# Last layer-1 result tile computed, copied out and stored in column parts

A Trainium2 kernel in raw Bass, reviewed for correctness before it was run.

## The reference

~~~python
import numpy as np
import jax
import jax.numpy as jnp
def _softmax(x, axis=-1):
    return jax.nn.softmax(x, axis=axis)
def _gelu(x):
    return jax.nn.gelu(x, approximate=True)
def _silu(x):
    return jax.nn.silu(x)
def _sigmoid(x):
    return jax.nn.sigmoid(x)
def _layernorm(x, axis=-1, eps=1e-05):
    m = jnp.mean(x, axis=axis, keepdims=True)
    v = jnp.var(x, axis=axis, keepdims=True)
    return (x - m) / jnp.sqrt(v + eps)
def _scatter_add(tgt, idx, src, axis=0):
    return tgt.at[idx].add(src)
def _segment_sum(src, seg, n):
    return jax.ops.segment_sum(src, seg, n)
kernel_name = 'mk_cond_resid_d2_seqx_r4_52c477'
def setup_inputs(seed: int=0):
    np.random.seed(seed)
    _w = jnp.asarray
    def _rec_inputs():
        import jax
        import jax.numpy as jnp
        _rk = jax.random.key(seed)
        x = -0.000125 + 0.9999 * jax.random.normal(jax.random.fold_in(_rk, 1), (8, 256, 1024), jnp.float32)
        _lenS = 256 - jax.random.randint(jax.random.fold_in(_rk, 7), (8,), 0, max(1, 256 // 4) + 1, jnp.int32)
        _lenS2 = 256 - jax.random.randint(jax.random.fold_in(_rk, 8), (8,), 0, max(1, 256 // 4) + 1, jnp.int32)
        itok_B_0_7 = jax.random.randint(jax.random.fold_in(_rk, 11), (8,), 0, 8, jnp.int32)
        itok_B_0_15 = jax.random.randint(jax.random.fold_in(_rk, 12), (8,), 0, 16, jnp.int32)
        return (x, itok_B_0_7, itok_B_0_15)
    x, itok_B_0_7, itok_B_0_15 = _rec_inputs()
    def _L0_cond_setup():
        import jax, jax.numpy as jnp
        import numpy as np
        TOP_K = 2
        LANG_BIAS = 5.0
        SCALING = 32.0 / 16.0
        LANGUAGE_PAD_ID = -1
        key = jax.random.key(seed)
        ks = jax.random.split(key, 6)
        B, T, D, O, E, R = (4, 512, 1024, 1024, 8, 16)
        x = jax.random.normal(ks[0], (B, T, D), dtype=jnp.float32)
        language_ids = jax.random.randint(ks[1], (B,), 0, E).astype(jnp.int64)
        W = jax.random.normal(ks[2], (O, D), dtype=jnp.float32) * (1.0 / np.sqrt(D))
        Wr = jax.random.normal(ks[3], (E, D), dtype=jnp.float32) * (1.0 / np.sqrt(D))
        A = jax.random.normal(ks[4], (E, R, D), dtype=jnp.float32) * (1.0 / np.sqrt(D))
        Bm = jax.random.normal(ks[5], (O, R), dtype=jnp.float32) * 0.0
        Bm = jnp.broadcast_to(Bm, (E, O, R)) + jax.random.normal(ks[5], (E, O, R), dtype=jnp.float32) * 0.02
        return {'x': x, 'language_ids': language_ids, 'W': W, 'Wr': Wr, 'A': A, 'B': Bm}
    _L0_cond_all = _L0_cond_setup()
    _L0_cond_in = {k: v for k, v in _L0_cond_all.items() if k in ('W', 'Wr', 'A', 'B')}
    del _L0_cond_all
    def _L1_cond_setup():
        import jax, jax.numpy as jnp
        import numpy as np
        MAX_LORAS = 16
        IN, OUT = (1024, 1024)
        B, S = (8, 512)
        key = jax.random.key(seed)
        k1, k2, k3 = jax.random.split(key, 3)
        x = jax.random.normal(k1, (B, S, IN), dtype=jnp.float32)
        adapter_ids = jax.random.randint(k2, (B,), 0, MAX_LORAS)
        weight = jax.random.normal(k3, (MAX_LORAS, OUT, IN), dtype=jnp.float32) * 0.02
        return {'x': x, 'adapter_ids': adapter_ids, 'weight': weight}
    _L1_cond_all = _L1_cond_setup()
    _L1_cond_in = {k: v for k, v in _L1_cond_all.items() if k in ('weight',)}
    del _L1_cond_all
    return {'x': x, 'itok_B_0_7': itok_B_0_7, 'itok_B_0_15': itok_B_0_15, 'L0_cond_W': _L0_cond_in['W'], 'L0_cond_Wr': _L0_cond_in['Wr'], 'L0_cond_A': _L0_cond_in['A'], 'L0_cond_B': _L0_cond_in['B'], 'L1_cond_weight': _L1_cond_in['weight']}
def reference(x, itok_B_0_7, itok_B_0_15, L0_cond_W, L0_cond_Wr, L0_cond_A, L0_cond_B, L1_cond_weight):
    import jax
    import jax.numpy as jnp
    def _L0_cond_ref(x, language_ids, W, Wr, A, B):
        import jax, jax.numpy as jnp
        import numpy as np
        TOP_K = 2
        LANG_BIAS = 5.0
        SCALING = 32.0 / 16.0
        LANGUAGE_PAD_ID = -1
        base = jnp.einsum('btd,od->bto', x, W)
        E = Wr.shape[0]
        logits = jnp.einsum('btd,ed->bte', x.astype(jnp.float32), Wr.astype(jnp.float32))
        expert_targets = language_ids
        valid = expert_targets >= 0
        tgt = jnp.where(valid, expert_targets, 0)
        bias = jax.nn.one_hot(tgt, E, dtype=logits.dtype) * LANG_BIAS
        bias = jnp.where(valid[:, None], bias, 0.0)
        logits = logits + bias[:, None, :]
        topw, topi = jax.lax.top_k(logits, TOP_K)
        weights = jax.nn.softmax(topw, axis=-1)
        gates = jnp.sum(jax.nn.one_hot(topi, E, dtype=weights.dtype) * weights[..., None], axis=-2)
        gates = gates.astype(x.dtype)
        h = jnp.einsum('btd,erd->bter', x, A)
        lora_out = jnp.einsum('bter,bte,eor->bto', h, gates, B)
        return base + SCALING * lora_out
    def _L1_cond_ref(x, adapter_ids, weight):
        import jax, jax.numpy as jnp
        import numpy as np
        MAX_LORAS = 16
        IN, OUT = (1024, 1024)
        B, S = (8, 512)
        w = weight[adapter_ids]
        return jnp.einsum('bsi,boi->bso', x, w)
    x = x + _L0_cond_ref(x, itok_B_0_7, L0_cond_W, L0_cond_Wr, L0_cond_A, L0_cond_B)
    x = x + _L1_cond_ref(x, itok_B_0_15, L1_cond_weight)
    return x
_drawn_inputs = setup_inputs
def setup_inputs(seed=0):
    import zlib
    import numpy as np
    out = dict(_drawn_inputs(seed))
    spreads = {}
    factors = {'L0_cond_Wr': 4.977}
    for name, (base, spread) in spreads.items():
        noise = np.random.default_rng([zlib.crc32(name.encode()), seed]).standard_normal(out[name].shape)
        drawn = base * np.exp(spread * noise) if base else spread * noise
        out[name] = jnp.asarray(drawn.astype(out[name].dtype))
    for name, factor in factors.items():
        out[name] = (out[name] * factor).astype(out[name].dtype)
    return out
~~~

## The kernel before

This version passed the check below.

Parts that the change does not touch are left out, as marked.

~~~python
import concourse.bass as bass
from concourse import mybir
from contextlib import ExitStack
def cond_resid_kernel(nc, x, lang_ids, adapter_ids, w0, wr, a, b, w1, out):
    F32 = mybir.dt.float32
    F32R = mybir.dt.float32r
    I32 = mybir.dt.int32
    U32 = mybir.dt.uint32
    ALU = mybir.AluOpType
    ACT = mybir.ActivationFunctionType
    NB, T, D = x.shape
    E, R, _ = a.shape
    NA = w1.shape[0]
    P = 128
    Q = 4
    S = P // Q
    DQ = D // Q
    M = D // P
    HM = M // 2
    HALF = 512
    XT = HALF // P
    TT = T // P
    SPANS = NB * T // (2 * HALF)
    ER = E * R
    FC = ER + E
    LANG_BIAS = 5.0
    SCALING = 2.0
    GATE_STEPS = 10
    WARM = 44
    FILL = 12
    assert ER == P and M == 8 and T == 2 * P and SPANS == 2 and HALF == HM * P
    ORDER = (1, 2, 6, 7, 5, 4, 3)
    AT = {i: j for j, i in enumerate(ORDER)}
    QUARTERS = ("11", "22", "21", "12")
    ADDED = ("11", "22", "12")
# ... lines 36 to 42 left out
    GROUPS = 3
    NW1 = NB * M
    L1_OUTS = NB * 2 * TT
    OUTS = 4
    KEPT = 4
    RAW = 3
    RAW1 = 5
    EARLY = 9
    EARLY_TURNS = 8
    LOADS = ([("a",)] + [x_item(0, 0, t) for t in range(XT)] + [("w", m) for m in range(HM)] +
             [x_item(0, 1, t) for t in range(XT)] + [("w", m) for m in range(HM, M)] + [("b",)] +
             [x_item(1, h, t) for h in range(2) for t in range(XT)])
    N_LOADS = len(LOADS)
    SLOT = {item: k % RAW for k, item in enumerate(LOADS)}
    for n in range(NW1):
        SLOT["w1", n] = (N_LOADS + n) % RAW if n < EARLY else (n - EARLY + RAW) % RAW1
    ALL_LOADS = LOADS + [("w1", n) for n in range(NW1)]
    TURN_AT = {item: k for k, item in enumerate(ALL_LOADS)}
    FILLS, BEFORE = {}, {}
# ... lines 62 to 66 left out
    PIECES = [("xt", t) for t in range(XT)] + [("wt", r) for r in range(HM)]
# ... lines 68 to 74 left out
    PIECE_AT = {p: k for k, p in enumerate(PIECES)}
    RING = 8
    UNITS = []
# ... lines 78 to 83 left out
    UNIT_AT = {u: n for n, u in enumerate(UNITS)}
# ... lines 85 to 89 left out
    x1_kept = nc.dram_tensor("x1_kept", [NB, P, M, T], F32, kind="Internal").ap()
    ctx = ExitStack()
    with ctx:
        def sb(name, shape, dt=F32):
            return ctx.enter_context(nc.sbuf_tensor(name, shape, dt))
        def sem(name):
            return ctx.enter_context(nc.semaphore(name))
        OP = HM * HALF
        W_SHAPE, X_SHAPE, RING_SHAPE, B_SHAPE = [P, 10 * OP], [P, M, D], [P, RING, HALF], [P, 2, D]
        with nc.sbuf_tensor("weights_f32", W_SHAPE, F32) as weights_f, \
                nc.sbuf_tensor("turned_w_f32", X_SHAPE, F32) as turned_wf, \
                nc.sbuf_tensor("tokens_f32", X_SHAPE, F32) as tokens_f, \
                nc.sbuf_tensor("ring_f32", RING_SHAPE, F32) as ring_f, \
                nc.sbuf_tensor("lora_b_f32", B_SHAPE, F32) as lora_b_f, \
                nc.sbuf_tensor("lora_g_f32", B_SHAPE, F32) as lora_g_f:
# ... lines 105 to 107 left out
        lora_b, lora_g = sb("lora_b", B_SHAPE, F32R), sb("lora_g", B_SHAPE, F32R)
        sums13 = sb("sums13", [P, HM, HALF])
        sums2 = sb("sums2", [P, HM, HALF])
        bT_hi, bT_lo = (lora_b[:, low] for low in range(2))
        bd_hi, bd_lo = sb("bd_hi", [ER, HALF], F32R), sb("bd_lo", [ER, HALF], F32R)
        gT_hi, gT_lo = (lora_g[:, low].rearrange("p (h f) -> p h f", h=2) for low in range(2))
        fac = sb("fac", [P, M, ER + S])
# ... lines 115 to 123 left out
        GT = 2 * XT
# ... lines 125 to 133 left out
        banks = ctx.enter_context(nc.psum_tensor("banks", [P, 8, HALF], F32))
        PLACES = ("1h", "1l", "2h", "2l", "6l", "4h", "7h", "5h", "6h", "3h")
# ... lines 136 to 140 left out
        def quarter_w(i, r, of=turned_wf):
            return of[:, r + (HM if i in (4, 5) else 0), (HALF if i in (3, 4) else 0):][:, 0:HALF]
        def u_part(i, r, low):
            if low and i in (7, 5, 4, 3):
# ... lines 145 to 148 left out
        b_turned = weights_f[:, op_at("3h"):op_at("3h") + D]
        bd_sum = weights_f[:, op_at("3h") + D:op_at("3h") + D + HALF]
        def s2_sum(r):
            return sums2[:, r]
# ... lines 153 to 155 left out
        def half_x(h, t, last):
            return tokens_f[:, h * XT + t, last * HALF:(last + 1) * HALF]
        def own_place(i, k, of):
            h, m = {7: (1, k), 5: (0, k), 4: (0, HM + k), 3: (1, HM + k)}[i]
# ... lines 160 to 171 left out
        def sides(p):
            kind = p[0]
            if kind == "xt":
                t = p[1]
                cut = slice(t * P, (t + 1) * P)
                return (tokens_f[:, t].rearrange("p (m f) -> p m f", m=M), early_hi[:, :, cut], early_lo[:, :, cut])
            if kind == "wt":
# ... lines 179 to 236 left out
        bd_summed = sem("bd_summed")
        hi_done = sem("hi_done")
        lo_done = sem("lo_done")
        steps = sem("steps")
        featured = sem("featured")
        h_copied = sem("h_copied")
        gate_steps = sem("gate_steps")
        drop_ready = sem("drop_ready")
        second_ready = sem("second_ready")
        gated_ready = sem("gated_ready")
        gT_turned = sem("gT_turned")
        gT_hi_done = sem("gT_hi_done")
        gT_done = sem("gT_done")
        lora_done = sem("lora_done")
        p1_copied = sem("p1_copied")
        p1_added = sem("p1_added")
        u2_copied = sem("u2_copied")
        u3_copied = sem("u3_copied")
        summed_up = sem("summed_up")
        c21_copied = sem("c21_copied")
        kept = [sem(f"kept{s}") for s in range(KEPT)]
        x1_hi_done = sem("x1_hi_done")
        x1_ready = sem("x1_ready")
        x1_loaded = [sem(f"x1_loaded{s}") for s in range(2)]
        w1_hi_done = sem("w1_hi_done")
        w1_ready = sem("w1_ready")
        l1_ready = sem("l1_ready")
        l1_copied = sem("l1_copied")
        stored = [sem(f"stored{s}") for s in range(OUTS)]
        def quarter_at(s, quarter, r):
            return 16 * s + HM * QUARTERS.index(quarter) + r
        def added_at(s, quarter, r):
            return 12 * s + HM * ADDED.index(quarter) + r
        def featured_at(s, h, t):
            return GT * s + XT * h + t
        def w1_part(g, low):
            if g % GROUPS == 2:
                return turned_w[:, HM * low:HM * (low + 1)].rearrange("p s (m f) -> p (s m) f", m=2)
            at = 4 * OP * (g % GROUPS) + 2 * OP * low
            return weights[:, at:at + 2 * OP].rearrange("p (m f) -> p m f", m=M)
        def w1_dest(n, low):
            return w1_part(n // HM, low)[:, :, (n % HM) * P:(n % HM + 1) * P]
        W1_TURNS = 4
        TURN_SLOT = [n % 2 if n < EARLY_TURNS else (n - EARLY_TURNS + 2) % W1_TURNS for n in range(NW1)]
        TURN_BEFORE = [max((k for k in range(n) if TURN_SLOT[k] == TURN_SLOT[n]), default=None) for n in range(NW1)]
        def w1_turn(n):
            at = 8 * OP + TURN_SLOT[n] * D
            return weights_f[:, at:at + D]
        def x1_place(row, low, of=tokens):
            at = (row % 2) * XT + (0 if low else 2)
            return of[:, at:at + 2]
        def x1_landed(row):
            if row == 0:
                return x1_place(row, 1, tokens_f)
            if row == 1:
                return turned_wf[:, HM:HM + 2]
            return lora_g_f[:] if row % 2 == 0 else sums2[:].rearrange("p (s a) f -> p s (a f)", s=2)
        def x1_stays(row, j):
            return row in (4, 5) and j == 1 or row in (6, 7) and j == 0
        def x1_source(row, j):
            if not x1_stays(row, j):
                return x1_landed(row)[:, j].rearrange("p (m t) -> p m t", t=T)
            home = stage if j else lora_b_f
            return home[:].rearrange("p a (b n t) -> p (a b) n t", b=2, t=T)[:, :, row % 2]
        def x1_half(row, low, j):
            return x1_place(row, low)[:, j].rearrange("p (m t) -> p m t", t=T)
        def x1_part(row, low):
            return x1_place(row, low).rearrange("p s (m f) -> p (s m) f", m=HM)
        def raw_tile(slot):
            return raw[:, slot] if slot < RAW else ring_f[:, 2 * (slot - RAW):2 * (slot - RAW) + 2]\
                .rearrange("p s f -> p (s f)")
        def l1_bank(o):
            return banks[:, (o + 4) % 8, :]
        block = ctx.enter_context(nc.Block())
        @block.sync
        def _(sp):
            def fill(item, rows):
                s = SLOT[item]
                for c in range(Q):
                    sp.dma_start(raw_tile(s)[c * S:(c + 1) * S, :].rearrange("p (q j) -> p q j", q=Q),
                                 rows[:, :, c * DQ:(c + 1) * DQ]).then_inc(raw_loaded[s], 16)
            def load(item):
                if BEFORE[item]:
                    sp.wait_ge(transposed, TURN_AT[BEFORE[item]] + 1)
                if item[0] == "b":
                    for c in range(Q):
                        sp.dma_start(raw_tile(SLOT[item])[c * S:(c + 1) * S, :].rearrange("p (e f) -> p e f", e=E // Q),
                                     b_pairs[c]).then_inc(raw_loaded[SLOT[item]], 16)
                elif item[0] == "a":
                    fill(item, a_rows[:, :].rearrange("(q s) d -> s q d", s=S))
                elif item[0] == "x":
                    t0 = item[1] * 2 * HALF + item[2] * HALF + item[3] * P
                    fill(item, x_rows[t0:t0 + P, :].rearrange("(q s) d -> s q d", s=S))
                else:
                    fill(item, w0.rearrange("(q m s) d -> m s q d", m=M, s=S)[item[1]])
            def load_w1(n):
                item = ("w1", n)
                if BEFORE[item]:
                    sp.wait_ge(transposed, TURN_AT[BEFORE[item]] + 1)
                else:
                    sp.wait_ge(steps, product_end(1, 3))
                fill(item, w1_rows[bass.ds(ids[n // M] * D, D), :].rearrange("(q m s) d -> m s q d", m=M, s=S)[n % M])
            for item in LOADS:
                load(item)
            sp.wait_ge(adapters_loaded, 16)
            ids = [sp.value_load(adapters[0:1, r:r + 1], min_val=0, max_val=NA - 1) for r in range(NB)]
            for n in range(NW1):
                load_w1(n)
        @block.gpsimd
        def _(pool):
            nc.gpsimd.memset(wr_raw, 0.0).then_inc(wr_zeroed, 1)
            nc.gpsimd.memset(ident[:], 0.0).then_inc(consts, 1)
            nc.gpsimd.iota(iota_i[:], [[1, E]], base=0, channel_multiplier=0).then_inc(consts, 1)
            pool.wait_ge(consts, 1)
            nc.gpsimd.affine_select(out=ident[:], in_=ident[:], compare_op=ALU.not_equal, fill=1.0, base=0,
                                    pattern=[[-1, P]], channel_multiplier=1).then_inc(consts, 1)
            pool.wait_ge(consts, 3)
            def add_ones(item):
                m = item[1] % M
                spot = raw_tile(SLOT[item]).rearrange("p (q j) -> p q j", q=Q)[:, :, m * S:(m + 1) * S]
                pool.wait_ge(raw_loaded[SLOT[item]], FILLS[item] * (Q * 16))
                nc.gpsimd.tensor_tensor(spot, spot, ident[:].rearrange("p (q j) -> p q j", q=Q), ALU.add)\
                    .then_inc(ones_added, 1)
            def make_t1(t):
                pool.wait_ge(transposed, TURN_AT[x_item(0, 1, t)] + 1)
                pool.wait_ge(featured, featured_at(0, 0, t) + 1)
                if t == 0:
                    pool.wait_ge(lo_done, PIECE_AT["wt", HM - 1] + 1)
                else:
                    pool.wait_ge(t2_done, t)
                nc.gpsimd.tensor_tensor(half_x(0, t, 0), half_x(1, t, 0), half_x(0, t, 0), ALU.subtract)\
                    .then_inc(t1_done, 1)
            for m in range(HM):
                add_ones(("w", m))
            make_t1(0)
            make_t1(1)
            make_t1(2)
            add_ones(("w", HM))
            make_t1(3)
            for r in range(1, HM):
                add_ones(("w", HM + r))
            def make_s1(r):
                pool.wait_ge(gate_steps, GATE_STEPS)
# ... lines 380 to 386 left out
        def _(dve):
            def turn(item):
                src = raw_tile(SLOT[item])
                if item[0] == "w":
                    dve.wait_ge(ones_added, item[1] + 1)
                    dst = turned_wf[:, item[1]]
                else:
                    dve.wait_ge(raw_loaded[SLOT[item]], FILLS[item] * (Q * 16))
# ... lines 395 to 403 left out
                if item[0] == "x":
                    if item[1] == 1:
                        dve.wait_ge(steps, product_end(0, 3 if item[2] else 4))
                    dst = tokens_f[:, item[2] * XT + item[3]]
                nc.vector.transpose(dst.rearrange("p (m q s) -> p q m s", m=M, q=Q),
                                    src.rearrange("p (q m j) -> p q m j", q=Q, m=M)).then_inc(transposed, 1)
            def low(p):
# ... lines 411 to 428 left out
            def make_t2(s, k):
                if s == 0:
                    dve.wait_ge(t1_done, k + 1)
                    dst, b22, t1 = t2_early[:, :, k * P:(k + 1) * P], half_x(1, k, 1), half_x(0, k, 0)
                    b22, t1 = (v.rearrange("p (m f) -> p m f", m=HM) for v in (b22, t1))
                else:
                    dve.wait_ge(t1_done, 2 * XT)
                    dve.wait_ge(steps, k_end(*UNITS[UNIT_AT[1, 6, k, 1] - RING][0:3]))
                    dst, b22, t1 = unit(1, 6, k, 1, ring_f), quarter_x(1, HM + k), quarter_x(0, k)
                nc.vector.tensor_tensor(dst, b22, t1, ALU.subtract).then_inc(t2_done, 1)
            def make_t3(s, t):
                dve.wait_ge(featured, featured_at(s, 1, t) + 1)
# ... lines 441 to 451 left out
            def sum_bd():
                nc.vector.tensor_tensor(bd_sum, b_turned[:, 0:HALF], b_turned[:, HALF:D], ALU.subtract)\
                    .then_inc(bd_summed, 1)
            def make_s4(r):
# ... lines 456 to 511 left out
            def add_p1(s, r):
                dve.wait_ge(steps, product_end(s, 2, r))
                dve.wait_ge(p1_copied, HM * s + r + 1)
                nc.vector.tensor_tensor(sums13[:, r], side_bank(s, r), sums13[:, r], ALU.add).then_inc(p1_added, 1)
            def add_up(s, quarter, r):
                dve.wait_ge(lora_done, quarter_at(s, quarter, r) + 1)
# ... lines 518 to 524 left out
                if KEPT <= e < quarter_at(1, "12", 0):
                    dve.wait_ge(kept[e % KEPT], e // KEPT * 16)
                part = (sums2 if quarter == "12" else sums13)[:, r]
                nc.vector.tensor_tensor(kept_slot(e), side_bank(s, r), part, ALU.add).then_inc(summed_up, 1)
            def x1_low(row):
# ... lines 530 to 703 left out
        def _(act):
# ... lines 705 to 709 left out
            def high(p):
# ... lines 711 to 736 left out
                else:
# ... lines 738 to 751 left out
                    if i in (1, 2):
                        last = UNITS[UNIT_AT[s, i, k, 1] - RING]
                        act.wait_ge(steps, k_end(*last[0:3]))
                nc.scalar.activation(sides(p)[1], sides(p)[0], ACT.Copy).then_inc(hi_done, 1)
            def highs(kind, *which):
                for r in range(HM):
                    high((kind, *which, r))
            def copy_h(s, h):
# ... lines 760 to 763 left out
                nc.scalar.activation(h_all[:, h * XT:(h + 1) * XT, :].rearrange("p (k i) f -> p k (i f)", i=2),
                                     features_of(s, h), ACT.Copy).then_inc(h_copied, 1)
            def exponentials(s):
                act.wait_ge(drop_ready, s + 1)
                nc.scalar.activation(second[:], drop[:], ACT.Exp).then_inc(second_ready, 1)
            def gT_high(s):
                act.wait_ge(gT_turned, s + 1)
                if s:
                    act.wait_ge(lora_done, 16)
                nc.scalar.activation(gT_hi, gT_ps(s), ACT.Copy).then_inc(gT_hi_done, 1)
            def copy_p1(s, r):
                act.wait_ge(steps, product_end(s, 1, r))
                if s:
                    act.wait_ge(summed_up, added_at(0, "22", r) + 1)
                nc.scalar.activation(sums13[:, r], main_bank(s, r), ACT.Copy).then_inc(p1_copied, 1)
            def copy_u2(s, r):
                act.wait_ge(steps, product_end(s, 6, r))
                if s:
                    act.wait_ge(summed_up, added_at(0, "12", r) + 1)
                else:
                    act.wait_ge(s4_done, r + 1)
                    act.wait_ge(lo_done, PIECE_AT["u", 6, r] + 1)
                nc.scalar.activation(sums2[:, r], main_bank(s, r), ACT.Copy).then_inc(u2_copied, 1)
            def copy_u3(s, r):
                act.wait_ge(steps, product_end(s, 7, r))
                act.wait_ge(summed_up, added_at(s, "11", r) + 1)
                nc.scalar.activation(sums13[:, r], main_bank(s, r), ACT.Copy).then_inc(u3_copied, 1)
            def keep(s, quarter, r):
                e = quarter_at(s, quarter, r)
                m = r + (HM if quarter[0] == "2" else 0)
                row = s * (NB // 2) + (HALF // T if quarter[1] == "2" else 0)
                if quarter == "21":
                    act.wait_ge(c21_copied, HM * s + r + 1)
                else:
                    act.wait_ge(summed_up, added_at(s, quarter, r) + 1)
                act.dma_start(x1_kept[row:row + HALF // T, :, m, :].rearrange("n p t -> p n t"),
                              kept_slot(e).rearrange("p (n t) -> p n t", t=T)).then_inc(kept[e % KEPT], 16)
            def keep_all(s, quarter):
                for r in range(HM):
                    keep(s, quarter, r)
            def copy_c21(s, r):
                e = quarter_at(s, "21", r)
                act.wait_ge(lora_done, e + 1)
                act.wait_ge(kept[e % KEPT], e // KEPT * 16)
                nc.scalar.activation(kept_slot(e), main_bank(s, r), ACT.Copy).then_inc(c21_copied, 1)
            def load_x1(row):
                if row < 2:
                    act.wait_ge(steps, product_end(1, 4))
                elif row == 3:
                    act.wait_ge(summed_up, added_at(1, "12", HM - 1) + 1)
                elif row >= 4:
                    act.wait_ge(x1_ready, 2 * (row - 1))
                for slot in range(KEPT):
                    act.wait_ge(kept[slot], (HM if row < NB // 2 else HM + 2) * 16)
                if row < NB // 2:
                    act.dma_start(x1_landed(row).rearrange("p s f -> p (s f)"),
                                  x1_kept[row].rearrange("p m t -> p (m t)")).then_inc(x1_loaded[row % 2], 16)
                else:
                    j = 0 if x1_stays(row, 1) else 1
                    act.dma_start(x1_landed(row)[:, j], x1_kept[row, :, j * HM:(j + 1) * HM]
                                  .rearrange("p m t -> p (m t)")).then_inc(x1_loaded[row % 2], 16)
            def x1_high(row):
                act.wait_ge(x1_loaded[row % 2], (row // 2 + 1) * 16)
                if row == 1:
                    act.wait_ge(steps, product_end(1, 3))
                elif row >= 2:
                    act.wait_ge(l1_ready, (row - 1) * 2 * TT)
                if row == NB // 2:
                    act.wait_ge(c21_copied, 2 * HM)
                    act.wait_ge(summed_up, added_at(1, "12", HM - 1) + 1)
                for j in range(2):
                    nc.scalar.activation(x1_half(row, 0, j), x1_source(row, j), ACT.Copy).then_inc(x1_hi_done, 1)
            def high_w1(n):
                g = n // HM
                act.wait_ge(transposed, TURN_AT["w1", n] + 1)
                if g < GROUPS:
                    act.wait_ge(steps, product_end(1, (2, 4, 3)[g]))
                else:
                    act.wait_ge(l1_ready, (g - GROUPS + 1) * TT)
                nc.scalar.activation(w1_dest(n, 0), w1_turn(n).rearrange("p (m f) -> p m f", m=M), ACT.Copy)\
                    .then_inc(w1_hi_done, 1)
            def put_out(o):
                row, half, t = o // (2 * TT), o // TT % 2, o % TT
                s = o % OUTS
                act.wait_ge(l1_ready, o + 1)
                if o < OUTS:
                    act.wait_ge(summed_up, added_at(1, "22", HM - 1) + 1)
                else:
                    act.wait_ge(stored[s], o // OUTS * 16)
                nc.scalar.activation(sums13[:, s].rearrange("p (q k s) -> p q k s", q=Q, k=HM),
                                     l1_bank(o).rearrange("p (k q s) -> p q k s", q=Q, k=HM),
                                     ACT.Copy).then_inc(l1_copied, 1)
                act.wait_ge(l1_copied, o + 1)
                dst = out_rows[row * T + t * P:row * T + (t + 1) * P, :]\
                    .rearrange("p (q h f) -> h p q f", q=Q, h=2)[half]
                act.dma_start(dst, sums13[:, s].rearrange("p (q f) -> p q f", q=Q)).then_inc(stored[s], 16)
            for t in range(XT):
                high(("xt", t))
            high(("wt", 0))
            high(("wt", 1))
            high(("wt", 2))
            copy_h(0, 0)
            high(("wt", 3))
            copy_p1(0, 0)
            copy_p1(0, 1)
            high(("x", 0, 6, 0))
            high(("x", 0, 6, 1))
            copy_p1(0, 2)
            high(("x", 0, 6, 2))
            copy_p1(0, 3)
            high(("x", 0, 6, 3))
            copy_h(0, 1)
            highs("u", 6)
            highs("u", 7)
            highs("x", 0, 7)
            exponentials(0)
            for r in range(HM):
                copy_u2(0, r)
            high(("b",))
            gT_high(0)
            def span(s):
                if s == 0:
                    highs("u", 5)
                highs("x", s, 5)
                for r in range(HM):
                    copy_u3(s, r)
                keep_all(s, "11")
                if s:
                    for n in range(4):
                        high_w1(n)
                else:
                    high(("bd",))
                    highs("u", 4)
                highs("x", s, 4)
                keep_all(s, "22")
                if s == 0:
                    highs("u", 3)
                highs("x", s, 3)
                if s:
                    load_x1(0)
                    load_x1(1)
                    high_w1(4)
                    high_w1(5)
                for r in range(HM):
                    copy_c21(s, r)
                if s == 0:
                    keep_all(s, "21")
                else:
                    high_w1(6)
                    high_w1(7)
                    x1_high(0)
            span(0)
            highs("x", 1, 1)
            keep_all(0, "12")
            copy_h(1, 0)
            copy_h(1, 1)
            exponentials(1)
            highs("x", 1, 2)
            for r in range(HM):
                copy_p1(1, r)
            highs("x", 1, 6)
            highs("x", 1, 7)
            for r in range(HM):
                copy_u2(1, r)
            gT_high(1)
            span(1)
            x1_high(1)
            high_w1(8)
            load_x1(3)
            high_w1(9)
            for o in range(L1_OUTS):
                for n in range(M + 2 + 2 * o, M + 2 + 2 * o + 2):
                    if n < NW1:
                        high_w1(n)
                put_out(o)
                row, last = o // (2 * TT), o % (2 * TT)
                if o == 0:
                    load_x1(2)
                elif last == 0 and row + 3 < NB:
                    load_x1(row + 3)
                elif last == 2 * TT - 1 and row + 2 < NB:
                    x1_high(row + 2)
            for s in range(OUTS):
                act.wait_ge(stored[s], L1_OUTS // OUTS * 16)
        @block.tensor
        def _(pe):
            pe.wait_ge(consts, 3)
            for _ in range(WARM):
                nc.tensor.matmul(banks[:, 0, 0:P], ident[:], ident[:], start=True, stop=True)
            def features(s, h):
                if s == 0 and h == 0:
                    pe.wait_ge(fac_done, 1)
                for t in range(XT):
                    if s and t % 2 == 0:
                        pe.wait_ge(c21_copied, 2 * h + t // 2 + 1)
                    pe.wait_ge(transposed, TURN_AT[x_item(s, h, t)] + 1)
                    xT = tokens_f[:, h * XT + t].rearrange("p (m f) -> p m f", m=M)
                    ps = banks[:, feature_bank(s, h, t), (t % 2) * FC:(t % 2 + 1) * FC]
                    for m in range(M):
                        mm = nc.tensor.matmul(ps, xT[:, m, :], fac[:, m, 0:FC], start=m == 0, stop=m == M - 1)
                    mm.then_inc(featured, 1)
            def step(s, i, k, r, bank, first):
                ps = bank.rearrange("p (t f) -> p t f", t=XT)
                u_hi, u_lo = (u_part(i, r, low)[:, k * P:(k + 1) * P] for low in range(2))
                x_hi, x_lo = x_part(s, i, k, 0), x_part(s, i, k, 1)
                nc.tensor.matmul(ps, u_hi, x_hi, start=first and k == 0, stop=False, skip_group_check=True)
                nc.tensor.matmul(ps, u_hi, x_lo, start=False, stop=False, skip_group_check=True)
                nc.tensor.matmul(ps, u_lo, x_hi, start=False, stop=k == HM - 1, skip_group_check=True)\
                    .then_inc(steps, 1)
            def lora(s, quarter, r):
                m = r + (HM if quarter[0] == "2" else 0)
                half = 1 if quarter[1] == "2" else 0
                ps = main_bank(s, r) if quarter == "21" else side_bank(s, r)
                c = slice(m * P, (m + 1) * P)
                b_hi, b_lo = (bd_hi[:, c], bd_lo[:, c]) if quarter == "12" else (bT_hi[:, c], bT_lo[:, c])
                nc.tensor.matmul(ps, b_hi, gT_hi[:, half, :], start=quarter == "11", stop=False, skip_group_check=True)
                nc.tensor.matmul(ps, b_hi, gT_lo[:, half, :], start=False, stop=False, skip_group_check=True)
                nc.tensor.matmul(ps, b_lo, gT_hi[:, half, :], start=False, stop=True,
                                 skip_group_check=True).then_inc(lora_done, 1)
            def turn_gated(s):
                pe.wait_ge(gate_steps, (s + 1) * GATE_STEPS)
                pe.wait_ge(p1_added, HM * s + 2)
                for j in range(GT):
                    turn_g = nc.tensor.transpose(gT_ps(s)[:, j // XT, (j % XT) * P:(j % XT + 1) * P],
                                                 h_all[:, j, 0:ER], ident[:])
                turn_g.then_inc(gT_turned, 1)
            def whole_piece(s, i, k):
                pe.wait_ge(lo_done, PIECE_AT["x", s, i, HM - 1 if (s, i) == (0, 6) else k] + 1)
                if s == 0 and k == 0:
                    pe.wait_ge(lo_done, PIECE_AT["u", i, HM - 1] + 1)
            def first_products():
                for r in range(HM):
                    pe.wait_ge(lo_done, PIECE_AT["wt", r] + 1)
                    for k in range(HM):
                        step(0, 1, k, r, main_bank(0, r), True)
                features(0, 1)
                for r in range(HM):
                    pe.wait_ge(h_copied, 1 + r // 2)
                    for k in range(HM):
                        step(0, 2, k, r, side_bank(0, r), True)
            def product(s, i, wait_bank, first, bank, ks=range(HM)):
                for k in ks:
                    whole_piece(s, i, k)
                    for r in range(HM):
                        if k == 0:
                            wait_bank(r)
                        step(s, i, k, r, bank(s, r), first)
            def span(s):
                product(s, 6, lambda r: pe.wait_ge(p1_copied, HM * s + r + 1), False, main_bank)
                product(s, 7, lambda r: pe.wait_ge(u2_copied, HM * s + r + 1), False, main_bank, range(2))
                turn_gated(s)
                product(s, 7, None, False, main_bank, range(2, HM))
                pe.wait_ge(gT_done, s + 1)
                pe.wait_ge(lo_done, PIECE_AT["b",] + 1)
                for r in range(HM):
                    pe.wait_ge(p1_added, HM * s + r + 1)
                    lora(s, "11", r)
                product(s, 5, lambda r: pe.wait_ge(summed_up, added_at(s, "11", r) + 1), True, side_bank)
                for r in range(HM):
                    lora(s, "22", r)
                product(s, 4, lambda r: pe.wait_ge(u3_copied, HM * s + r + 1), False, main_bank)
                for r in range(HM):
                    lora(s, "21", r)
                product(s, 3, lambda r: pe.wait_ge(summed_up, added_at(s, "22", r) + 1), False, side_bank)
                pe.wait_ge(lo_done, PIECE_AT["bd",] + 1)
                for r in range(HM):
                    lora(s, "12", r)
            features(0, 0)
            for _ in range(FILL):
                nc.tensor.matmul(banks[:, 0, 0:P], ident[:], ident[:], start=True, stop=True)
            first_products()
            span(0)
            features(1, 0)
            features(1, 1)
            product(1, 1, lambda r: pe.wait_ge(summed_up, added_at(0, "12", r) + 1), True, main_bank)
            product(1, 2, lambda r: pe.wait_ge(h_copied, 3 + r // 2), True, side_bank)
            span(1)
            for row in range(NB):
                pe.wait_ge(x1_ready, 2 * (row + 1))
                for j in range(2):
                    g = 2 * row + j
                    pe.wait_ge(w1_ready, (g + 1) * HM)
                    for t in range(TT):
                        o = g * TT + t
                        if o < HM:
                            pe.wait_ge(c21_copied, HM + o + 1)
                        elif o < 2 * HM:
                            pe.wait_ge(summed_up, added_at(1, "12", o - HM) + 1)
                        else:
                            pe.wait_ge(l1_copied, o - 7)
                        tok = slice(t * P, (t + 1) * P)
                        for m in range(M):
                            x_hi, x_lo = x1_part(row, 0)[:, m, tok], x1_part(row, 1)[:, m, tok]
                            w_hi, w_lo = w1_part(g, 0)[:, m, :], w1_part(g, 1)[:, m, :]
                            nc.tensor.matmul(l1_bank(o), x_hi, w_hi, start=m == 0, stop=False)
                            nc.tensor.matmul(l1_bank(o), x_hi, w_lo, start=False, stop=False)
                            mm = nc.tensor.matmul(l1_bank(o), x_lo, w_hi, start=False, stop=m == M - 1)
                        mm.then_inc(l1_ready, 1)
_INS = ['x', 'itok_B_0_7', 'itok_B_0_15', 'L0_cond_W', 'L0_cond_Wr', 'L0_cond_A', 'L0_cond_B', 'L1_cond_weight']
_OUTS = [((8, 256, 1024), 'float32')]
def kernel(**inputs):
    import numpy as _np
    import concourse.bacc as _bacc
    from concourse import mybir as _mybir
    from concourse.bass_utils import run_bass_kernel_spmd as _run
    nc = _bacc.Bacc("TRN2", target_bir_lowering=False, num_devices=1, dynamic_dma_scratch_size=1024)
    arrays, args = {}, []
    for name in _INS:
        a = _np.ascontiguousarray(inputs[name])
        arrays[f"in_{name}_dram"] = a
        args.append(nc.dram_tensor(f"in_{name}_dram", a.shape, _mybir.dt.from_np(a.dtype), kind="ExternalInput").ap())
    for i, (shape, dtype) in enumerate(_OUTS):
        dt = _mybir.dt.from_np(_np.dtype(dtype))
        args.append(nc.dram_tensor(f"out_{i}_dram", shape, dt, kind="ExternalOutput").ap())
    cond_resid_kernel(nc, *args)
    r = _run(nc, [arrays], core_ids=[0])
    got = tuple(r.results[0][f"out_{i}_dram"] for i in range(len(_OUTS)))
    return got[0]
~~~

## The change

The kernel's tail is the last layer-1 result: its matmuls, the ScalarE copy out of PSUM and the store to DRAM run one after another. The change introduces `result_parts(o)`, which gives one part for every result except the last and two column halves for the last. TensorE finishes and signals the first half before starting the second, so ScalarE can copy and store the first half while the second is still being multiplied. Semaphore waits and the final drain are recounted for the extra part.

~~~diff
--- before.py
+++ after.py
@@ -304,8 +304,11 @@
             return x1_place(row, low).rearrange("p s (m f) -> p (s m) f", m=HM)
         def raw_tile(slot):
             return raw[:, slot] if slot < RAW else ring_f[:, 2 * (slot - RAW):2 * (slot - RAW) + 2]\
                 .rearrange("p s f -> p (s f)")
+        def result_parts(o):
+            parts = 2 if o == L1_OUTS - 1 else 1
+            return [slice(n * HALF // parts, (n + 1) * HALF // parts) for n in range(parts)]
         def l1_bank(o):
             return banks[:, (o + 4) % 8, :]
         block = ctx.enter_context(nc.Block())
         @block.sync
@@ -849,15 +852,20 @@
                 if o < OUTS:
                     act.wait_ge(summed_up, added_at(1, "22", HM - 1) + 1)
                 else:
                     act.wait_ge(stored[s], o // OUTS * 16)
-                nc.scalar.activation(sums13[:, s].rearrange("p (q k s) -> p q k s", q=Q, k=HM),
-                                     l1_bank(o).rearrange("p (k q s) -> p q k s", q=Q, k=HM),
-                                     ACT.Copy).then_inc(l1_copied, 1)
-                act.wait_ge(l1_copied, o + 1)
                 dst = out_rows[row * T + t * P:row * T + (t + 1) * P, :]\
                     .rearrange("p (q h f) -> h p q f", q=Q, h=2)[half]
-                act.dma_start(dst, sums13[:, s].rearrange("p (q f) -> p q f", q=Q)).then_inc(stored[s], 16)
+                parts = len(result_parts(o))
+                for n in range(parts):
+                    ks, fs = slice(n * HM // parts, (n + 1) * HM // parts), slice(n * P // parts, (n + 1) * P // parts)
+                    act.wait_ge(l1_ready, o + n + 1)
+                    nc.scalar.activation(sums13[:, s].rearrange("p (q k s) -> p q k s", q=Q, k=HM)[:, :, ks],
+                                         l1_bank(o).rearrange("p (k q s) -> p q k s", q=Q, k=HM)[:, :, ks],
+                                         ACT.Copy).then_inc(l1_copied, 1)
+                    act.wait_ge(l1_copied, o + n + 1)
+                    act.dma_start(dst[:, :, fs], sums13[:, s].rearrange("p (q f) -> p q f", q=Q)[:, :, fs])\
+                        .then_inc(stored[s], 16)
             for t in range(XT):
                 high(("xt", t))
             high(("wt", 0))
             high(("wt", 1))
@@ -943,9 +951,9 @@
                     load_x1(row + 3)
                 elif last == 2 * TT - 1 and row + 2 < NB:
                     x1_high(row + 2)
             for s in range(OUTS):
-                act.wait_ge(stored[s], L1_OUTS // OUTS * 16)
+                act.wait_ge(stored[s], sum(len(result_parts(o)) for o in range(s, L1_OUTS, OUTS)) * 16)
         @block.tensor
         def _(pe):
             pe.wait_ge(consts, 3)
             for _ in range(WARM):
@@ -1051,15 +1059,17 @@
                             pe.wait_ge(summed_up, added_at(1, "12", o - HM) + 1)
                         else:
                             pe.wait_ge(l1_copied, o - 7)
                         tok = slice(t * P, (t + 1) * P)
-                        for m in range(M):
-                            x_hi, x_lo = x1_part(row, 0)[:, m, tok], x1_part(row, 1)[:, m, tok]
-                            w_hi, w_lo = w1_part(g, 0)[:, m, :], w1_part(g, 1)[:, m, :]
-                            nc.tensor.matmul(l1_bank(o), x_hi, w_hi, start=m == 0, stop=False)
-                            nc.tensor.matmul(l1_bank(o), x_hi, w_lo, start=False, stop=False)
-                            mm = nc.tensor.matmul(l1_bank(o), x_lo, w_hi, start=False, stop=m == M - 1)
-                        mm.then_inc(l1_ready, 1)
+                        for cols in result_parts(o):
+                            for m in range(M):
+                                x_hi, x_lo = x1_part(row, 0)[:, m, tok], x1_part(row, 1)[:, m, tok]
+                                w_hi, w_lo = w1_part(g, 0)[:, m, cols], w1_part(g, 1)[:, m, cols]
+                                ps = l1_bank(o)[:, cols]
+                                nc.tensor.matmul(ps, x_hi, w_hi, start=m == 0, stop=False)
+                                nc.tensor.matmul(ps, x_hi, w_lo, start=False, stop=False)
+                                mm = nc.tensor.matmul(ps, x_lo, w_hi, start=False, stop=m == M - 1)
+                            mm.then_inc(l1_ready, 1)
 _INS = ['x', 'itok_B_0_7', 'itok_B_0_15', 'L0_cond_W', 'L0_cond_Wr', 'L0_cond_A', 'L0_cond_B', 'L1_cond_weight']
 _OUTS = [((8, 256, 1024), 'float32')]
 def kernel(**inputs):
     import numpy as _np
~~~

## The check

The check is the build for the chip, then a run in the instruction-level simulator with its race detector on. The run must end, and the outputs must be finite and agree with the reference within bounds. The ways it can end:

A. it passes
B. a data race: two accesses to the same memory (SBUF, PSUM or DRAM) that nothing orders, a PSUM bank conflict among them
C. a semaphore race: a wait that different increments can meet, or an increment or clear that is not ordered with a wait and can change what the wait sees
D. deadlock or hang: instructions wait on each other for ever, whether the build finds the cycle, the simulator stops, or the run times out
E. NaN or inf turns up in an output or on the way
F. wrong values: finite, but they differ from the reference by more than the check allows
G. a read of memory that was never written or still holds another tile's data, or an access out of bounds
H. the build refuses the kernel: no space, an operand or instruction that the hardware rules do not allow, or a check of the builder such as low-precision accumulation
I. the chip stops the program with an error

## The review, before the run

Constants: NB = 8, TT = 2 and HALF = 512, so L1_OUTS = 32. Only o = 31 has two parts, columns 0:256 and 256:512. For every other o the new code reduces to the old.

**PSUM bank of o = 31 (least trusted).** `l1_bank(31)` is `banks[:, (31 + 4) % 8, :]`, bank 3. Both parts lie in this one 2 KiB bank, on all 128 partitions.
- TensorE runs 24 matmuls into columns 0:256, and the last raises `l1_ready` to 32. It goes straight on to 24 matmuls into columns 256:512 of the same bank. No wait stands between the parts; the only one, `pe.wait_ge(l1_copied, o - 7)`, comes before both.
- ScalarE, for n = 0, passes `act.wait_ge(l1_ready, o + n + 1)` at 32 and reads columns 0:256 of bank 3.
- Nothing orders that read against the second part's writes. By moving columns alone, the second part takes about 24 × 256 / 2.4 GHz, or 2.6 µs. The copy takes a few hundred ns, so the two almost surely overlap in time.

The bytes are disjoint, but the bank and its quadrants are shared. The Trainium skill's page "PSUM — Partial Sum Buffer" says a TensorE write and a ScalarE read in one bank × quadrant collide even at disjoint columns. It advises guarding by bank.

The old code kept whole banks apart: the reader waited for the complete tile, and the next writer of that bank waited on `l1_copied`. The visible first-layer waits on `p1_copied`, `u2_copied`, `summed_up` and `c21_copied` follow the same pattern. A detector that tracks PSUM by bank will report this pair. One that compares only bytes will not.

**Accumulation bits.** The second part's `start=m == 0` clears the bank's written bits, not its data. The first group has already stopped, so its sums stay. `features` already places two groups one after the other in one bank. The values should therefore be right in a model without collisions.

**Semaphore counts.**
- `l1_ready`: 31 + 2 = 33. ScalarE waits for 32, then 33. The other visible waits are lower: `high_w1` reaches 26 at g = 15 and `x1_high` reaches 24.
- `l1_copied`: ScalarE waits for 32, then 33. TensorE needs at most 24.
- `stored[3]`: before o = 31 it stands at 7 × 16 = 112, as the reuse wait requires. Two stores bring it to 144, and the new drain wait is 9 × 16 = 144. The other slots wait for 128. The final wait needs both stores in full, so sharing the semaphore is harmless.

No wait depends on a later increment, so there is no deadlock.

**SBUF staging.** `sums13[:, 3]` is reused only after `stored[3] >= 112`. The first store reads f = 0:64 of each q, while the second copy writes f = 64:128. These bytes are interleaved but disjoint. Each store waits for its own copy.

**Layout.** The bank view has column = k·128 + q·32 + s. `ks` = 0:2 selects columns 0:256 and 2:4 selects 256:512, matching `cols`. In SBUF, f = k·32 + s, so those k map to f = 0:64 and 64:128, matching `fs`. `dst` is [p, q, f] with f = 128, so `dst[:, :, fs]` has the same shape as its source. The two stores hit disjoint DRAM columns.

**Operands.** `w1_part(15, low)` takes the `g % 3 == 0` branch and has shape [P, 8, 512], so `[:, m, cols]` is in range. The dtypes and the order of the three products are unchanged. Each fp32 output half is 1 KiB, inside one bank. Nothing new is read before it is written.

A passes 0.25, B 0.67, C 0.01, D 0.01, E 0.01, F 0.02, G 0.01, H 0.01, I 0.01.

Forecast: B

## The result

The version failed with a data race.

~~~text
PsumBankConflict: PSUM bank conflict (core 0): Activation READ(banks) and the earlier PE WRITE(banks) both use PSUM bank 3, partitions 0-31, and nothing orders them: the earlier instruction is PE instruction #1756 and engine Activation is only synchronized with PE instructions through #1736. Two engines may not access one 2048-byte PSUM bank within the same 32-partition quadrant at the same time, reads included and whether or not their bytes overlap (here partitions 0-127 on PE and 0-127 on Activation): the bank is one single-ported RAM per partition and the hardware does not arbitrate. On trn2 the NEFF runs to completion and NRT reports TRAINIUM_NC_ERROR_TYPE_PSUM_COLLISION (NRT_EXEC_COMPLETED_WITH_ERR, code 1004), a colliding read can return corrupted data and a colliding Activation or DVE write is mostly dropped; measured for every pairing of a PE write, an Activation read or write and a DVE read or write in one block, clean across quadrants and across banks. Order the two with a semaphore wait, or put them on different banks. (neuron-cc's scheduler fences such pairs, in a pass concourse does not run; Tile serializes the accesses to each PSUM bank.)
Prior Instruction I-5529 :  PE Matmult out=[dt.float32@banks_set+1792:[[4096, 128], [1, 256]]] in=[dt.float32r@weights_set+7424:[[20480, 128], [1, 256]], dt.float32r@tokens_set+7808:[[8192, 128], [1, 128]]] start_tensor_calc=False stop_tensor_calc=False tile_size=(128, 128) tile_position=(0, 0) 
Current Instruction I-3556 : ACT Activation wait:S[l1_ready]>=32 out=[dt.float32@sums13_set+1536:[[2048, 128], [128, 4], [1, 64]]] in=[dt.float32@banks_set+1536:[[4096, 128], [32, 4], [128, 2], [1, 32]], 0, 1, 0] func=ActivationFunctionType.Copy  update:S[l1_copied]++1
~~~

## The repair

A later version passed the same check. Against the failing version:

~~~diff
--- before.py
+++ after.py
@@ -854,19 +854,19 @@
                 else:
                     act.wait_ge(stored[s], o // OUTS * 16)
                 dst = out_rows[row * T + t * P:row * T + (t + 1) * P, :]\
                     .rearrange("p (q h f) -> h p q f", q=Q, h=2)[half]
                 parts = len(result_parts(o))
                 for n in range(parts):
                     ks, fs = slice(n * HM // parts, (n + 1) * HM // parts), slice(n * P // parts, (n + 1) * P // parts)
                     act.wait_ge(l1_ready, o + n + 1)
                     nc.scalar.activation(sums13[:, s].rearrange("p (q k s) -> p q k s", q=Q, k=HM)[:, :, ks],
-                                         l1_bank(o).rearrange("p (k q s) -> p q k s", q=Q, k=HM)[:, :, ks],
+                                         l1_bank(o + n).rearrange("p (k q s) -> p q k s", q=Q, k=HM)[:, :, ks],
                                          ACT.Copy).then_inc(l1_copied, 1)
                     act.wait_ge(l1_copied, o + n + 1)
                     act.dma_start(dst[:, :, fs], sums13[:, s].rearrange("p (q f) -> p q f", q=Q)[:, :, fs])\
                         .then_inc(stored[s], 16)
             for t in range(XT):
                 high(("xt", t))
             high(("wt", 0))
             high(("wt", 1))
             high(("wt", 2))
@@ -1054,23 +1054,25 @@
                     for t in range(TT):
                         o = g * TT + t
                         if o < HM:
                             pe.wait_ge(c21_copied, HM + o + 1)
                         elif o < 2 * HM:
                             pe.wait_ge(summed_up, added_at(1, "12", o - HM) + 1)
                         else:
                             pe.wait_ge(l1_copied, o - 7)
                         tok = slice(t * P, (t + 1) * P)
-                        for cols in result_parts(o):
+                        for n, cols in enumerate(result_parts(o)):
+                            if n:
+                                pe.wait_ge(l1_copied, o + n - 7)
                             for m in range(M):
                                 x_hi, x_lo = x1_part(row, 0)[:, m, tok], x1_part(row, 1)[:, m, tok]
                                 w_hi, w_lo = w1_part(g, 0)[:, m, cols], w1_part(g, 1)[:, m, cols]
-                                ps = l1_bank(o)[:, cols]
+                                ps = l1_bank(o + n)[:, cols]
                                 nc.tensor.matmul(ps, x_hi, w_hi, start=m == 0, stop=False)
                                 nc.tensor.matmul(ps, x_hi, w_lo, start=False, stop=False)
                                 mm = nc.tensor.matmul(ps, x_lo, w_hi, start=False, stop=m == M - 1)
                             mm.then_inc(l1_ready, 1)
 _INS = ['x', 'itok_B_0_7', 'itok_B_0_15', 'L0_cond_W', 'L0_cond_Wr', 'L0_cond_A', 'L0_cond_B', 'L1_cond_weight']
 _OUTS = [((8, 256, 1024), 'float32')]
 def kernel(**inputs):
     import numpy as _np
     import concourse.bacc as _bacc
~~~

## Which parts matter

Each of these was run through the same check:

- only the part of the repair at lines 863 to 863 (from `l1_bank(o).rearrange("p (k q s) -> p q k s", q=Q, k=HM)[:, :, ks],`) of the failing version: failed with a data race, as before
- only the part of the repair at lines 1063 to 1063 (from `for cols in result_parts(o):`) of the failing version: failed with a data race, as before
- only the part of the repair at lines 1067 to 1067 (from `ps = l1_bank(o)[:, cols]`) of the failing version: failed with a data race ("PsumBankConflict: PSUM bank conflict (core 0): DVE READ(banks) and the earlier PE WRITE(banks) both use PSUM bank 3, partitions 0-31, and nothing orders them: the earlier instruction is PE instruction #971 and engine DVE is only synchronized with PE instructions through #968. Two engines may not access one 2048-byte PSUM bank within the same 32-partition quadrant at the same time, reads included and whether or not their bytes overlap (here partitions 0-127 on PE and 0-127 on DVE): the bank is one single-ported RAM per partition and the hardware does not ")
- the repair without its part at lines 863 to 863 (from `l1_bank(o).rearrange("p (k q s) -> p q k s", q=Q, k=HM)[:, :, ks],`) of the failing version: gave wrong values ("output 0 (8, 256, 1024): relative error 1.773e-01 (under 2e-2 is asked for); farthest at (7, 247, 455): -3.381824016571045 for 6.372157573699951")
- the repair without its part at lines 1063 to 1063 (from `for cols in result_parts(o):`) of the failing version: failed with a data race ("PsumBankConflict: PSUM bank conflict (core 0): DVE READ(banks) and the earlier PE WRITE(banks) both use PSUM bank 3, partitions 0-31, and nothing orders them: the earlier instruction is PE instruction #971 and engine DVE is only synchronized with PE instructions through #968. Two engines may not access one 2048-byte PSUM bank within the same 32-partition quadrant at the same time, reads included and whether or not their bytes overlap (here partitions 0-127 on PE and 0-127 on DVE): the bank is one single-ported RAM per partition and the hardware does not ")
- the repair without its part at lines 1067 to 1067 (from `ps = l1_bank(o)[:, cols]`) of the failing version: failed with a data race, as before

## Why

**The fault.** For o = 31, `for cols in result_parts(o):` runs twice, and both trips write `ps = l1_bank(o)[:, cols]`. `l1_bank(31)` is bank (31 + 4) % 8 = 3 both times. The first trip ends with `mm.then_inc(l1_ready, 1)`, which raises `l1_ready` to 32, and TensorE goes straight on to the second trip. The one wait on `l1_copied`, `pe.wait_ge(l1_copied, o - 7)`, stands before both trips. In `put_out(31)`, ScalarE passes `act.wait_ge(l1_ready, o + n + 1)` at 32 and copies columns 0:256 out of bank 3. The bytes are disjoint, but the bank and its quadrants are the same.

**The message.** The printed operands fix the pair.
- The PE output at 1792 is 3·512 + 256, the second half of bank 3.
- The weights offset 7424 is 4096 + 6·512 + 256, so `w_lo` at m = 6. The tokens offset 7808 is 6144 + 6·256 + 128, so `x_hi` at m = 6, t = 1.
- That is the 20th of the second part's 24 matmuls, and 1736 + 20 = 1756. So #1736 is the first part's last matmul, the one that raised `l1_ready` to 32.
- The Activation carries `wait:S[l1_ready]>=32` and reads from 1536 = 3·512.

**The repair.** It cures the fault.
- `ps = l1_bank(o + n)[:, cols]` moves the second part to bank (32 + 4) % 8 = 4, so the copy from bank 3 and the matmuls no longer meet.
- `l1_bank(o + n)` in `put_out` makes the second copy read bank 4.
- `for n, cols in enumerate(result_parts(o)):` defines `n` for TensorE.
- `pe.wait_ge(l1_copied, o + n - 7)` waits for 25. Bank 4 was last used by o = 24, whose copy raises the count to 25, while the earlier wait had asked only for 24. Copy 24 needs no later TensorE work, so the wait adds no cycle.

**The runs of parts.** The reader's line alone, and the `enumerate` part with its wait alone, each fail as before: TensorE still writes bank 3 in both trips, and a wait for 25 says nothing about copy 31.

Without the reader's line the race is gone but the values are wrong. ScalarE reads bank 3, columns 256:512, which by the bank rotation were last written by o = 23. The farthest error, (7, 247, 455), fits: row 7, second token tile, and 455 = 256 + 128 + 71, so f = 71 lies in the second part's 64:128.

The two runs that have the `ps` change but not the `enumerate` part fail elsewhere. There `n` is not bound in the TensorE function. The enclosing function's visible loop `for n in range(NW1):` leaves it at 63 (left-out lines could rebind it). Then o = 0 goes to bank (0 + 63 + 4) % 8 = 3 instead of 4. The numbers agree: 32 × 24 = 768 matmuls end at #1736, so layer 1 starts after #968, and #971 is the third matmul of o = 0. DVE is synchronized only through #968.

**Not settled.** Those two runs fail because of the stray `n`, so they do not test the added wait. The repair without only that wait was not run. Whether it would race is not settled by the visible code. `pe.wait_ge(l1_copied, o - 7)` asks only for 24, but TensorE also waits on `pe.wait_ge(w1_ready, (g + 1) * HM)`, and ScalarE issues its last two `high_w1` calls only after copy 25, so the left-out code that raises `w1_ready` may already order the second part's write to bank 4 after the copy of o = 24. The recounted waits on `l1_ready`, `l1_copied` and `stored`, and the slices `ks` and `fs`, are the same in the failing and the passing version and have no part in the fault.

## On a chip

Yes, if the two overlap in time, which the second part's 24 matmuls make likely: the run would end with status 1004 and the first half of the last result could be copied out with wrong elements. This rests on the Trainium skill's page "PSUM — Partial Sum Buffer", which reports a TensorE write against a ScalarE read in one bank and quadrant as a collision even at disjoint columns. The tool message says the same, and this kernel was not run on a chip.

## The review in hindsight

The review was right, and the printed pair is the one it named. The deciding step was to compute the bank, "`l1_bank(31)` is `banks[:, (31 + 4) % 8, :]`, bank 3", and then to look for a wait between the parts: "the only one, `pe.wait_ge(l1_copied, o - 7)`, comes before both". It did not stop at disjoint bytes but applied the rule per bank and quadrant.

It left open whether the detector tracks banks or only bytes, and the 0.25 for A reflects that; the message settles it for banks. Its judgement that the semaphore counts, the staging slot and the layout were sound is borne out, since the repaired version keeps all of them and passes.

## What to carry to other kernels

When a PSUM tile is split so that one half is drained while the other is still being multiplied, give each half its own bank. Disjoint columns of one bank do not separate two engines. The extra bank has a previous reader, so recount the wait that protects it, and move writer and reader together: changing only the writer here gave finite wrong values. When a loop is edited to use an index, check that the index is bound in that function, because Python may silently take a leftover of the same name from an enclosing one.
